# A change to a kernel

A Trainium2 kernel in raw Bass. Each change is traced through the code before it is run; then its result is given, and at the end why.

## The inputs

From the reference program:

~~~python
kernel_name = 'mk_gnn_ffn_d4_gnn_r32_e10b88'
~~~

The reference program's inputs, by name, type and shape:

~~~text
x: float32 [3125, 256]
src: int32 [53125]
dst: int32 [53125]
edge_attr_8: float32 [53125, 8]
edge_weight: float32 [53125]
L0_gnn_W: float32 [4, 256, 64]
L0_gnn_a_src: float32 [4, 64, 1]
L0_gnn_a_dst: float32 [4, 64, 1]
L0_ffn_router_w: float32 [8, 256]
L0_ffn_w1: float32 [8, 256, 256]
L0_ffn_b1: float32 [8, 256]
L0_ffn_w2: float32 [8, 256, 256]
L0_ffn_b2: float32 [8, 256]
L1_gnn_W_rel: float32 [256, 256]
L1_gnn_b_rel: float32 [256]
L1_gnn_W_root: float32 [256, 256]
L1_gnn_gamma: float32 [256]
L1_gnn_beta: float32 [256]
L1_ffn_W1: float32 [256, 1024]
L1_ffn_b1: float32 [1024]
L1_ffn_Wg: float32 [1024, 8]
L1_ffn_bg: float32 [8]
L1_ffn_Wd: float32 [8, 1024, 256]
L1_ffn_bd: float32 [8, 256]
L2_gnn_W1: float32 [256, 256]
L2_gnn_as1: float32 [256]
L2_gnn_ad1: float32 [256]
L2_gnn_b1: float32 [256]
L2_gnn_W2: float32 [256, 256]
L2_gnn_as2: float32 [256]
L2_gnn_ad2: float32 [256]
L2_gnn_b2: float32 [256]
L2_gnn_W3: float32 [256, 256]
L2_gnn_as3: float32 [256]
L2_gnn_ad3: float32 [256]
L2_gnn_b3: float32 [256]
L2_ffn_Wr: float32 [256, 8]
L2_ffn_br: float32 [8]
L2_ffn_ln_g: float32 [8, 256]
L2_ffn_ln_b: float32 [8, 256]
L2_ffn_W1: float32 [8, 256, 1024]
L2_ffn_b1: float32 [8, 1024]
L2_ffn_W2: float32 [8, 1024, 256]
L2_ffn_b2: float32 [8, 256]
L3_gnn_c1_w1: float32 [256, 256]
L3_gnn_c1_b1: float32 [256]
L3_gnn_c1_w2: float32 [256, 256]
L3_gnn_c1_b2: float32 [256]
L3_gnn_c1_g: float32 [256]
L3_gnn_c1_b: float32 [256]
L3_gnn_bn1_g: float32 [256]
L3_gnn_bn1_b: float32 [256]
L3_gnn_c2_w1: float32 [256, 256]
L3_gnn_c2_b1: float32 [256]
L3_gnn_c2_w2: float32 [256, 256]
L3_gnn_c2_b2: float32 [256]
L3_gnn_c2_g: float32 [256]
L3_gnn_c2_b: float32 [256]
L3_gnn_bn2_g: float32 [256]
L3_gnn_bn2_b: float32 [256]
L3_ffn_Wr: float32 [256, 8]
L3_ffn_br: float32 [8]
L3_ffn_W1: float32 [8, 256, 512]
L3_ffn_b1: float32 [8, 512]
L3_ffn_W2: float32 [8, 512, 256]
L3_ffn_b2: float32 [8, 256]
L3_ffn_gamma: float32 [256]
L3_ffn_beta: float32 [256]
~~~

## The kernel

This version passes the check below. Parts that the changes do not touch are left out, as marked.

~~~python
from contextlib import ExitStack
import concourse.bass as bass
from concourse import mybir
F32 = mybir.dt.float32
BF16 = mybir.dt.bfloat16
I32 = mybir.dt.int32
I16 = mybir.dt.int16
U16 = mybir.dt.uint16
ALU = mybir.AluOpType
ACT = mybir.ActivationFunctionType
AX_X = mybir.AxisListType.X
RMAX = bass.bass_isa.ReduceOp.max
N, E, C = 3125, 53125, 256
P = 125
T = N // P
CH = E // P
# ... lines 17 to 23 left out
R_CH = CH // T
ROUNDS = CH // R_CH
WIN = 160
# ... lines 27 to 39 left out
    count = 0
# ... lines 41 to 54 left out
    def sb(self, name, shape, dt=F32):
        return self.stack.enter_context(self.nc.sbuf_tensor(self.tag + name, shape, dt))
    def psum(self, name, shape, dt=F32):
        return self.stack.enter_context(self.nc.psum_tensor(self.tag + name, shape, dt))
    def sem(self, name):
        self.sems.append(self.nc.alloc_semaphore(self.tag + name))
        return self.sems[-1]
# ... lines 62 to 64 left out
    def __init__(self, eng, sem, base=0):
        self.eng, self.sem, self.base, self.n = eng, sem, base, 0
# ... lines 67 to 70 left out
def tile(t):
    return bass.ds(t, 1)
# ... lines 73 to 76 left out
class Graph:
    def __init__(self, nc, stack):
        def sb(name, shape, dt=F32):
            return stack.enter_context(nc.sbuf_tensor(name, shape, dt))
# ... lines 81 to 87 left out
        self.ones = sb("ones", [128, P])
        self.range = sb("chunk_range", [P, 2, 3, 32], I32)
        self.windows = sb("windows", [P, 3, 32], I32)
        self.tiles = sb("group_tiles", [P, 3, 32], I32)
# ... lines 92 to 95 left out
        before = eng.value_load(own[:, 2, tile(j)], min_val=0, max_val=most * T)
        return rounds, before
    def chunks_of(self, eng, j, spans=True):
        first = eng.value_load(self.range[0:1, int(spans), 0, tile(j)], min_val=0, max_val=CH - 1)
        return first, *self.rounds_of(eng, j, spans)
    def tiles_of(self, eng, r):
        first = eng.value_load(self.tiles[0:1, 0, tile(r)], min_val=0, max_val=T - 1)
        count = eng.value_load(self.tiles[0:1, 1, tile(r)], min_val=1, max_val=T)
        before = eng.value_load(self.tiles[0:1, 2, tile(r)], min_val=0, max_val=T * ROUNDS)
        return first, count, before
    def windows_of(self, eng, r):
        most = -(-N // WIN)
        first = eng.value_load(self.windows[0:1, 0, tile(r)], min_val=0, max_val=N - 1)
        count = eng.value_load(self.windows[0:1, 1, tile(r)], min_val=1, max_val=most)
        before = eng.value_load(self.windows[0:1, 2, tile(r)], min_val=0, max_val=most * ROUNDS)
        return first, count, before
def window_at(nc, first, w):
    at = nc.s_assert_within(first + w * WIN, 0, N - 1, skip_runtime_bounds_check_because="a round's last window starts at or before its last destination")
    return bass.ds(at, WIN)
def tile_at(nc, first, q):
    return nc.s_assert_within(first + q, 0, T - 1, skip_runtime_bounds_check_because="the tiles of a group end at its last tile")
def visit_after(nc, g, eng, r, q, count):
    r = nc.s_assert_within(r + (q + 1) // count, 0, ROUNDS, skip_runtime_bounds_check_because="the visits of a group end with it")
    first = eng.value_load(g.tiles[0:1, 0, tile(r)], min_val=0, max_val=T - 1)
    return r, tile_at(nc, first, (q + 1) % count)
def turn_of(nc, v):
    return bass.ds(nc.s_assert_within(v % 2, 0, 1, skip_runtime_bounds_check_because="a remainder by two"), 1)
def chunk_at(nc, first, i, u=U):
    return nc.s_assert_within(first + i * u, 0, CH - 1, skip_runtime_bounds_check_because="the rounds of a tile start at or before its last chunk")
def load_graph(nc, g, src, dst, weight, x, X):
    with Phase(nc) as ph:
# ... lines 127 to 131 left out
        ends = ph.sb("ends", [P, 2, CH])
# ... lines 133 to 162 left out
        def _(pool):
# ... lines 164 to 171 left out
            pool.partition_all_reduce(ends_all[:], ends[:], P, RMAX).then_inc(joined, 1)
# ... lines 173 to 181 left out
        def _(dve):
# ... lines 183 to 194 left out
            dve.sem_inc(ends_ready, 1)
# ... lines 196 to 205 left out
            dve.sem_inc(reached, 1)
# ... lines 207 to 268 left out
    then(dve.scalar_tensor_tensor(out=var[:], in0=diff[:], scalar=0.25, in1=var[:], op0=ALU.mult, op1=ALU.add))
# ... lines 270 to 274 left out
def normalize(nc, g, X, XT, XN=None, unit_rows=False, twice=False, table=None):
    with Phase(nc) as ph:
# ... lines 277 to 340 left out
        def _(act):
            act.sem_inc(slot_kept, GT)
            act.sem_inc(kept, GT)
# ... lines 344 to 348 left out
            with act.Fori(0, NG) as i:
                for k in range(GT):
                    if XN is not None:
                        act.wait_ge(slot_ready, i * GT + k + 1)
                        act.activation(XN[:, tile(i * GT + k), :].rearrange("p a c -> p (a c)"), slot[:, k], ACT.Copy,
                                       scale=inv[:, tile(i * GT + k)] if twice else 1.0).then_inc(slot_kept, 1)
# ... lines 355 to 358 left out
        def _(pe):
            pe.sem_inc(slot_turned, GT)
# ... lines 361 to 368 left out
def project(nc, g, XT, weight, out, bias=None, relu=False, table=None, fold=(), att=None):
# ... lines 370 to 372 left out
    with Phase(nc) as ph:
# ... lines 374 to 389 left out
        def _(sp):
            sp.dma_start(w[:, :, 0:width], weight.rearrange("(h p) n -> p h n", p=128)).then_inc(loaded, 16)
            if bias is not None:
                sp.dma_start(b_row[:], bias).then_inc(loaded, 16)
            for n, (_, v) in enumerate(fold):
                sp.dma_start(vec[:, n], v.partition_broadcast(128)).then_inc(loaded, 16)
            if table:
                with sp.Fori(0, NG) as i:
                    sp.wait_ge(kept, (i + 2) * GT)
                    for dram, lo, n in table:
                        sp.dma_start(dram[bass.ds(i * GN, GN), :].rearrange("(t p) c -> p t c", p=P),
                                     out[:, bass.ds(i * GT, GT), lo:lo + n]).then_inc(stored, 16)
                sp.wait_ge(stored, 16 * NG * len(table))
        @block.vector
        def _(dve):
            dve.wait_ge(loaded, 16 * n_loads)
            then = Steps(dve, folded)
            at = width
# ... lines 408 to 420 left out
        def _(pe):
            pe.sem_inc(multiplied, GT)
# ... lines 423 to 436 left out
        def _(act):
            act.sem_inc(kept, GT)
            with act.Fori(0, NG) as i:
                for k in range(GT):
                    act.wait_ge(multiplied, (i + 1) * GT + k + 1)
                    act.activation(out[:, tile(i * GT + k), :].rearrange("p a c -> p (a c)"), acc[:, k, 0:full],
                                   ACT.Relu if relu else ACT.Copy).then_inc(kept, 1)
def supply_indices(nc, g, eng, index, index_ready, free, copy):
    def span(j):
        first, rounds, before = g.chunks_of(eng, j)
        with eng.Fori(0, rounds) as i:
            c = chunk_at(nc, first, i)
            for k in range(U):
                eng.wait_ge(free[k], before + i)
                copy(index[:, k:k + 1], g.src[:, bass.ds(c + k, 1)]).then_inc(index_ready, 1)
    with eng.Fori(0, SPANS_N) as j:
        span(j)
def gather_messages(g, pool, table, message, message_ready, index, index_ready):
    total = pool.value_load(g.range[0:1, 1, 2, SPANS_N:SPANS_N + 1], min_val=SPANS_N, max_val=-(-CH // U) * SPANS_N)
    with pool.Fori(0, total) as i:
        for k in range(U):
            pool.wait_ge(index_ready, i * U + k + 1)
# ... lines 459 to 461 left out
def aggregate(nc, g, table, AT):
    with Phase(nc) as ph:
# ... lines 464 to 467 left out
        index_ready = ph.sem("index_ready")
        message_ready = [ph.sem(f"message_ready{k}") for k in range(R_CH)]
        spread_ready = ph.sem("spread_ready")
        used = [ph.sem(f"used{k}") for k in range(R_CH)]
# ... lines 472 to 474 left out
        def _(act):
            with act.Fori(0, ROUNDS) as r:
                before = g.windows_of(act, r)[2]
                for k in range(R_CH):
                    act.wait_ge(used[k], before)
                    act.copy(index[:, k:k + 1], g.src[:, bass.ds(r * R_CH + k, 1)]).then_inc(index_ready, 1)
        @block.gpsimd
        def _(pool):
            with pool.Fori(0, ROUNDS) as r:
                for k in range(R_CH):
                    pool.wait_ge(index_ready, r * R_CH + k + 1)
# ... lines 486 to 489 left out
        def _(dve):
            dve.memset(AT[:], 0.0).then_inc(added, 1)
            with dve.Fori(0, ROUNDS) as r:
                first, count, before = g.windows_of(dve, r)
                with dve.Fori(0, count) as w:
                    window = window_at(nc, first, w)
                    for k in range(R_CH):
                        dve.wait_ge(used[k], before + w)
                        dve.tensor_scalar(spread[:, k], g.iota[:, window], g.dstf[:, bass.ds(r * R_CH + k, 1)],
                                          g.weight[:, bass.ds(r * R_CH + k, 1)], ALU.is_equal, ALU.mult).then_inc(spread_ready, 1)
                    dve.wait_ge(used[R_CH - 1], before + w + 1)
# ... lines 501 to 504 left out
        def _(pe):
            with pe.Fori(0, ROUNDS) as r:
                first, count, before = g.windows_of(pe, r)
                with pe.Fori(0, count) as w:
                    pe.wait_ge(added, before + w + 1)
                    for k in range(R_CH):
                        pe.wait_ge(spread_ready, (before + w) * R_CH + k + 1)
                        pe.wait_ge(message_ready[k], r * 16 + 16)
                        for h in range(KH):
                            last = pe.matmul(acc[:, h, 0:WIN], message[:, k, h * 128:(h + 1) * 128], spread[:, k],
                                             start=(k == 0), stop=(k == R_CH - 1))
                        last.then_inc(used[k], 1)
def finite(g, lo, hi):
    return g.iota[:, lo:hi].bitcast(BF16)
def count_edges(nc, g, counts, expert_rows):
    with Phase(nc) as ph:
        srcf = ph.sb("srcf", [P, CH + PAD])
        from_ = ph.sb("from", [P, UC, N], BF16)
        to = ph.sb("to", [P, UC, P], BF16)
        zero16 = ph.sb("zero16", [P, P], BF16)
# ... lines 525 to 528 left out
        setup = ph.sem("setup")
# ... lines 530 to 538 left out
        def _(dve):
            dve.tensor_copy(srcf[:], g.src[:]).then_inc(setup, 1)
            dve.tensor_copy(ident16[:], g.ident[0:P, 0:P]).then_inc(setup, 1)
            dve.memset(zero16[:], 0.0).then_inc(setup, 1)
            dve.memset(has_loop[:, 0:LOOPED], 1.0).then_inc(setup, 1)
            dve.memset(has_loop[:, LOOPED:T], 0.0).then_inc(setup, 1)
            dve.wait_ge(setup, 5)
            with dve.Fori(0, T) as j:
                first, rounds, before = g.chunks_of(dve, j, spans=False)
                with dve.Fori(0, rounds) as i:
                    c = chunk_at(nc, first, i, UC)
                    for k in range(UC):
                        dve.wait_ge(used[k], before + i)
                        dve.tensor_scalar(to[:, k], g.iota[:, nodes(j)], g.dstf[:, bass.ds(c + k, 1)], None,
                                          ALU.is_equal).then_inc(ready, 1)
                        dve.tensor_scalar(from_[:, k], g.iota[:, 0:N], srcf[:, bass.ds(c + k, 1)], None,
                                          ALU.is_equal).then_inc(ready, 1)
# ... lines 556 to 559 left out
        def _(pe):
            pe.wait_ge(setup, 5)
            with pe.Fori(0, T) as j:
                rounds, before = g.rounds_of(pe, j, spans=False)
                pe.wait_ge(tile_kept, j)
                for b, (lo, hi) in enumerate(SPANS):
                    pe.matmul(acc[:, b, 0:hi - lo], zero16[:], finite(g, lo, hi), start=True, stop=False)
                pe.nop(nofuse=True)
                with pe.Fori(0, rounds) as i:
                    for k in range(UC):
                        pe.wait_ge(ready, (before + i) * (2 * UC) + 2 * k + 2)
                        for b, (lo, hi) in enumerate(SPANS):
                            last = pe.matmul(acc[:, b, 0:hi - lo], to[:, k], from_[:, k, lo:hi], start=False, stop=False)
                        last.then_inc(used[k], 1)
                for b, (lo, hi) in enumerate(SPANS):
                    last = pe.matmul(acc[:, b, 0:hi - lo], zero16[:], finite(g, lo, hi), start=False, stop=True)
                last.then_inc(tile_done, 1)
        @block.scalar
        def _(act):
            with act.Fori(0, T) as j:
                act.wait_ge(tile_done, j + 1)
                act.wait_ge(stored, j * 16)
                for b, (lo, hi) in enumerate(SPANS):
                    last = act.activation(total[:, lo:hi], acc[:, b, 0:hi - lo], ACT.Copy)
# ... lines 584 to 595 left out
PARTS_OF = 3
PIECES = ((0, 5), (5, 4), (9, 4), (13, 4))
def attend_edges(nc, g, table, a_dst, dst_flat, dst_row, X):
    W = C + HEADS
    GE = R_CH * P
    AW = PARTS_OF * HEADS
    NP = len(PIECES)
# ... lines 603 to 611 stand in the diff
        index = ph.sb("index", [P, 2, R_CH], I32)
        message = ph.sb("message", [P, 2, R_CH, W])
        dst_all = ph.sb("dst_all", [128, 2, GE], I16)
        from_dst = ph.sb("from_dst", [P, 2, GE], BF16)
        spread = ph.sb("spread", [P, R_CH, P])
        logit = ph.sb("logit", [P, R_CH, HEADS])
# ... lines 618 to 630 left out
        row_made = ph.sem("row_made")
        row_stored = ph.sem("row_stored")
        counted = ph.sem("counted")
        setup = ph.sem("setup")
        step = ph.sem("step")
# ... lines 636 to 641 stand in the diff
        term_ready = ph.sem("term_ready")
        term_used = ph.sem("term_used")
        part_ready = ph.sem("part_ready")
        turned = ph.sem("turned")
# ... lines 646 to 648 left out
        raised = ph.sem("raised")
        scaled = ph.sem("scaled")
        spread_ready = ph.sem("spread_ready")
        spread_used = ph.sem("spread_used")
# ... lines 653 to 659 stand in the diff
        STEPS = 5
        def over_groups(eng, one):
            with eng.Fori(0, ROUNDS // 2) as i:
                for m in range(2):
                    one(i * 2 + m, i, m)
# ... lines 665 to 696 stand in the diff
                act.activation(message[:, m, :, C:W], logit[:], ACT.Exp, bias=minus[:, 0:1]).then_inc(raised, 1)
                with act.Fori(0, count) as q:
                    act.wait_ge(change_ready, before + q + 1)
# ... lines 700 to 711 stand in the diff
            act.activation(peak_of[:], peak_of[:], ACT.Exp, bias=minus[:, 0:1]).then_inc(last_done, 1)
# ... lines 713 to 729 stand in the diff
                then(dve.tensor_copy(a_part[:, :, n], value[:]))
                if n < PARTS_OF - 1:
                    then(dve.tensor_tensor(rest[:], value[:], a_part[:, :, n], ALU.subtract))
# ... lines 733 to 762 stand in the diff
                dve.wait_ge(term_used, r + 3)
                dve.wait_ge(landed[m], (i + 1) * (16 * R_CH))
                then(dve.tensor_tensor(logit[:], logit[:], message[:, m, :, C:W], ALU.add))
                then(dve.scalar_tensor_tensor(out=logit[:], in0=logit[:], scalar=0.2, in1=logit[:], op0=ALU.mult, op1=ALU.max))
                then(dve.tensor_tensor(logit[:], logit[:], g.weight[:, bass.ds(r * R_CH, R_CH)].unsqueeze(2).to_broadcast([P, R_CH, HEADS]), ALU.mult))
                dve.tensor_reduce(part_max[:], logit[:].rearrange("p k h -> p (k h)"), AX_X, ALU.max).then_inc(part_ready, 1)
                dve.wait_ge(turned, r + 1)
                then(dve.tensor_reduce(top[:, 1:2], small[0:1, 0:P], AX_X, ALU.max))
                dve.tensor_tensor(top[:, 0:1], top[:, 0:1], top[:, 1:2], ALU.max).then_inc(top_ready, 1)
                dve.wait_ge(peak_ready, r + 1)
                dve.tensor_scalar(minus[:], small[:, 256:257], -1.0, None, ALU.mult).then_inc(logit_ready, 1)
                then(dve.tensor_copy(peak[:], small[:, 256:257]))
                dve.wait_ge(raised, r + 1)
                for lo, n in PIECES:
# ... lines 777 to 782 stand in the diff
                    dve.wait_ge(factor_ready, v + 1)
                    dve.tensor_scalar(change[:], peak_of[:, tile(t)], peak[:, 0:1], None, ALU.subtract).then_inc(change_ready, 1)
                    after, t_after = visit_after(nc, g, dve, r, q, count)
                    spreads(after, t_after, v + 1)
                    dve.wait_ge(change_ready, v + 1)
                    dve.wait_ge(factor_ready, v + 2)
                    dve.wait_ge(spread_used, v * NP + 2 * NP)
                    dve.tensor_tensor(peak_of[:, tile(t)], peak_of[:, tile(t)], peak[:, 0:1], ALU.max).then_inc(visit_added, 1)
                    o = total[:, tile(t), :].rearrange("p a c -> p (a c)")
                    dve.scalar_tensor_tensor(out=o, in0=o, scalar=factor[:, 0:1], in1=acc[:, turn_of(nc, v), 0:W].rearrange("p a c -> p (a c)"),
# ... lines 793 to 805 stand in the diff
            f = peak_of[:].unsqueeze(2).to_broadcast([P, T, HEADS])
            then(dve.tensor_tensor(den[:], total[:, :, C:W], f, ALU.mult))
            then(dve.tensor_scalar(den[:], den[:], 1e-10, None, ALU.add))
            then(dve.reciprocal(den[:], den[:]))
            then(dve.tensor_tensor(den[:], den[:], f, ALU.mult))
            o = total[:, :, 0:C].rearrange("p t (h o) -> p t h o", h=HEADS)
            then(dve.tensor_tensor(o, o, den[:].unsqueeze(3).to_broadcast([P, T, HEADS, HO]), ALU.mult))
# ... lines 813 to 824 stand in the diff
                    one_of = from_dst[:, turn_of(nc, before + q)].rearrange("p a e -> p (a e)")
                    for k in range(R_CH):
                        last = pe.matmul(at[:, k * AW:(k + 1) * AW], one_of[:, k * P:(k + 1) * P],
                                         a_part[:, tile(t)].rearrange("p a n h -> p (a n h)"), start=False, stop=False)
                    last.then_inc(from_used, 1)
                pe.matmul(at, zero16[:, 0:P], zero16[:], start=False, stop=True).then_inc(term_ready, 1)
            def one(r, i, m, more=True):
                if more:
                    terms(r + 1, 1 - m)
                first, count, before = g.tiles_of(pe, r)
                pe.wait_ge(part_ready, r + 1)
                pe.transpose(small[0:1, 0:P], part_max[:], g.ident[0:P, 0:P]).then_inc(turned, 1)
                pe.wait_ge(top_ready, r + 1)
                pe.matmul(small[:, 256:257], g.ones[0:1, 0:P], top[:, 0:1], start=True, stop=True).then_inc(peak_ready, 1)
                with pe.Fori(0, count) as q:
                    v = before + q
                    at = acc[:, turn_of(nc, v), 0:W].rearrange("p a c -> p (a c)")
                    pe.wait_ge(visit_added, v * 2 + 1)
                    for s, (lo, n) in enumerate(PIECES):
                        pe.wait_ge(spread_ready, v * NP + s + 1)
                        pe.wait_ge(scaled, r * NP + s + 1)
                        for k in range(lo, lo + n):
                            last = pe.matmul(at, spread[:, k], message[:, m, k], start=(k == 0), stop=(k == R_CH - 1))
                        last.then_inc(spread_used, 1)
            terms(0, 0)
            over_groups(pe, one)
            one(ROUNDS - 1, ROUNDS // 2, 0, more=False)
# ... lines 852 to 859 left out
def first_largest(dve, then, values, order, pick, key, peak, n_rows):
    full = [values.shape[0], n_rows, values.shape[-1]]
    then(dve.tensor_reduce(peak, values, AX_X, ALU.max))
    then(dve.tensor_tensor(pick, values, peak.unsqueeze(2).to_broadcast(full), ALU.is_equal))
    then(dve.tensor_tensor(pick, pick, order, ALU.mult))
    then(dve.tensor_reduce(key, pick, AX_X, ALU.max))
    then(dve.tensor_tensor(pick, order, key.unsqueeze(2).to_broadcast(full), ALU.is_equal))
# ... lines 867 to 908 left out
def place(nc, g, picks, slot, plan):
    K = len(picks)
    MORE = N // UN
    with Phase(nc) as ph:
# ... lines 913 to 936 left out
        def _(pe):
# ... lines 938 to 940 left out
            pe.matmul(acc[:, 1, 0:T * NX], g.ones[0:P, :], both[:].rearrange("p t e -> p (t e)"), start=True, stop=True).then_inc(counted, 1)
        @block.vector
        def _(dve):
# ... lines 944 to 948 left out
            dve.sem_inc(picked, 1)
# ... lines 950 to 980 left out
def deal_rows(nc, XN, slot, K, dealt):
    with Phase(nc) as ph:
        index = ph.sb("index", [P, GT, K], I32)
        sent = ph.sb("sent", [P, GT, C])
        index_ready = ph.sem("index_ready")
# ... lines 986 to 989 left out
        def _(dve):
            with dve.Fori(0, NG) as i:
                for t in range(GT):
                    dve.wait_ge(stored[t], i * (16 * K))
                    dve.tensor_copy(index[:, t], slot[:, tile(i * GT + t), 0:K].rearrange("p a k -> p (a k)")).then_inc(index_ready, 1)
# ... lines 995 to 1001 left out
        def _(pool):
            with pool.Fori(0, NG) as i:
                for t in range(GT):
                    pool.wait_ge(index_ready, i * GT + t + 1)
# ... lines 1006 to 1012 left out
def collect_rows(nc, made, slot, weight, K, X, keep=None):
    R = GT * K
    BLOCKS = [(k, first, count) for k in range(K) for first, count in PARTS]
    with Phase(nc) as ph:
        index = ph.sb("index", [P, K, GT], I32)
        got = ph.sb("got", [P, R, C])
        index_ready = ph.sem("index_ready")
# ... lines 1020 to 1024 left out
        def _(act):
            with act.Fori(0, NG) as i:
                for k, first, count in BLOCKS:
                    act.wait_ge(used, i * R + k * GT + first + count)
                    act.copy(index[:, k, first:first + count],
                             slot[:, bass.ds(i * GT + first, count), k:k + 1].rearrange("p t a -> p (t a)")).then_inc(index_ready, 1)
        @block.gpsimd
        def _(pool):
            with pool.Fori(0, NG) as i:
                for n, (k, first, count) in enumerate(BLOCKS):
                    pool.wait_ge(index_ready, i * len(BLOCKS) + n + 1)
# ... lines 1036 to 1040 left out
        def _(dve):
            dve.sem_inc(used, R)
# ... lines 1043 to 1054 left out
def experts_on_units(nc, g, dealt, made, plan, w1, b1, w2, b2, hidden, gain=None, offset=None):
    HC = hidden // 128
    one_up = w1.shape[0] == 1
    with Phase(nc) as ph:
# ... lines 1059 to 1151 left out
        def _(act):
            act.dma_start(rows_in[:], unit_rows(dealt, 0)).then_inc(rows_loaded, 16)
            def expert(e, s, q, units, before):
                act.wait_ge(loaded[s], (q + 1) * 16 * n_loads)
                act.nop(nofuse=True)
                with act.Fori(0, units) as i:
# ... lines 1158 to 1162 left out
                    for h in range(KH):
                        if gain is not None:
                            act.activation(xT[:, h], turned[:, h * UN:(h + 1) * UN], ACT.Identity, bias=offset_s[:, s, h:h + 1],
                                           scale=gain_s[:, s, h:h + 1]).then_inc(xT_ready, 1)
# ... lines 1167 to 1169 left out
                    for c in range(HC):
                        act.wait_ge(up_done, v * HC + c + 1)
                        act.activation(hid[:, c], up[:, c % 4, 0:UN], ACT.Gelu, bias=b1s[:, s, c:c + 1]).then_inc(hid_ready, 1)
            over_experts(act, expert)
        @block.vector
        def _(dve):
            def expert(e, s, q, units, before):
# ... lines 1177 to 1186 left out
                dve.sem_inc(slot_free[s], 1)
# ... lines 1188 to 1201 left out
def experts(nc, g, XT, share, out, w1, b1, w2, hidden, gain=None, offset=None, pairs=4, choose=None):
    HC = hidden // 128
    with Phase(nc) as ph:
# ... lines 1205 to 1272 left out
        def _(act):
            with act.Fori(0, pairs) as q:
                for s in range(2):
# ... lines 1276 to 1279 left out
                    with act.Fori(0, NG) as i:
# ... lines 1281 to 1283 left out
                        for first, count in PARTS:
                            for c in range(HC):
                                act.wait_ge(up_done, unit * UP + n + 1)
                                act.activation(hid[:, c, first * P:(first + count) * P], up[:, n % 3, 0:count * P], ACT.Gelu,
                                               bias=b1s[:, s, c:c + 1]).then_inc(hid_ready, 1)
                                n += 1
        @block.vector
        def _(dve):
            with dve.Fori(0, pairs) as q:
                for s in range(2):
# ... lines 1294 to 1310 left out
                    dve.sem_inc(slot_free[s], 1)
def dense_features(nc, g, inputs, bias, out):
    M = len(inputs)
    with Phase(nc) as ph:
# ... lines 1315 to 1322 left out
        def _(sp):
            for m, (weight, _) in enumerate(inputs):
                sp.dma_start(w[:, m], weight.rearrange("(h p) n -> p h n", p=128)).then_inc(loaded, 16)
            sp.dma_start(b[:], bias).then_inc(loaded, 16)
# ... lines 1327 to 1340 left out
        def _(act):
            act.sem_inc(kept, 4)
            act.wait_ge(loaded, 16 * (M + 1))
            with act.Fori(0, NG) as i:
                for n in range(4):
                    o, (first, count) = n // 2, PARTS[n % 2]
                    act.wait_ge(multiplied, i * 4 + n + 1)
                    act.activation(out[:, o, nodes(i * GT + first, count)], acc[:, n, 0:count * P], ACT.Identity,
                                   bias=b[:, o:o + 1]).then_inc(kept, 1)
def norm_over_nodes(nc, g, F, gamma, beta, relu, add=None):
    with Phase(nc) as ph:
# ... lines 1352 to 1357 left out
        scale = ph.sb("scale", [128, KH])
# ... lines 1359 to 1397 left out
        def _(act):
# ... lines 1399 to 1405 left out
            for h in range(KH):
                act.activation(F[:, h], F[:, h], ACT.Relu if relu else ACT.Identity, bias=shift[:, h:h + 1],
                               scale=scale[:, h:h + 1]).then_inc(normed, 1)
# ... lines 1409 to 1440 left out
def hidden_logits(nc, g, XT, w1, b1, wg, bg, logits):
    hidden = w1.shape[-1]
    HC = hidden // 128
    with Phase(nc) as ph:
# ... lines 1445 to 1493 left out
        def _(act):
            act.wait_ge(loaded, 64)
            with act.Fori(0, NG) as i:
                for m, (first, count) in enumerate(PARTS):
                    act.wait_ge(gate_done, i * 2)
                    for c in range(HC):
                        act.wait_ge(up_done, i * UP + m * HC + c + 1)
                        act.activation(hid[:, m, c, 0:count * P], up[:, c % 4, 0:count * P], ACT.Gelu,
                                       bias=b1s[:, c:c + 1]).then_inc(hid_ready, 1)
# ... lines 1503 to 1514 left out
def attend_nodes(nc, g, counts, XT, weight, a_src, a_dst, bias, out):
    W = 6
    with Phase(nc) as ph:
# ... lines 1518 to 1531 left out
        count = ph.sb("count", [P, 3, N], U16)
# ... lines 1533 to 1568 left out
        def over_tiles(eng, one, begin=0):
# ... lines 1570 to 1574 left out
        def _(sp):
# ... lines 1576 to 1578 left out
            sp.dma_start(b_all[:], bias.partition_broadcast(P)).then_inc(loaded, 16)
            def one(t, i, k):
                sp.wait_ge(count_free, t + 1)
                sp.dma_start(count[:, k % 3], counts[nodes(t), :]).then_inc(count_ready[k % 3], 16)
            over_tiles(sp, one)
        @block.vector
        def _(dve):
            dve.sem_inc(count_free, 3)
            dve.sem_inc(acc_free, 2)
# ... lines 1588 to 1606 left out
            def mask(t, i, k, before=None):
                s = k % 2
                dve.wait_ge(count_ready[k % 3], (i * 2 + k // 3 + 1) * 16)
                dve.tensor_scalar(pen[:], count[:, k % 3], 0.0, -BIG, ALU.is_equal, ALU.mult).then_inc(pen_made, 1)
# ... lines 1611 to 1625 left out
            def one(t, i, k, begins=True, masks=True, ends=True):
                s = k % 2
                if begins:
                    leaky(t, k)
                if masks:
                    mask(t + 1, i, k + 1, before=t)
                dve.wait_ge(raised, t + 1)
                dve.tensor_tensor_reduce(out=e[:, s], in0=e[:, s], in1=count[:, k % 3], scale=1.0, scalar=0.0, op0=ALU.mult,
                                         op1=ALU.add, accum_out=den[:, s:s + 1]).then_inc(weighed, 1)
                dve.wait_ge(weighed, t + 1)
                dve.tensor_scalar(den[:, s:s + 1], den[:, s:s + 1], 1e-16, None, ALU.add).then_inc(count_free, 1)
                dve.wait_ge(count_free, t + 4)
                dve.reciprocal(den[:, s:s + 1], den[:, s:s + 1]).then_inc(den_ready, 1)
                if ends:
                    end(t - 1, k - 1, through=t)
# ... lines 1641 to 1662 left out
        def _(act):
            def spread_low(t, k):
                act.wait_ge(masked, t + 1)
                act.wait_ge(leaky_ready, t)
                act.activation(e_low[:], e[:, k % 2], ACT.Identity, bias=low[:, tile(t)], scale=0.2).then_inc(e_low_ready, 1)
            def exponents(t, k):
# ... lines 1669 to 1671 left out
                act.activation(e[:, s], e[:, s], ACT.Exp, bias=minus[:, s:s + 1]).then_inc(raised, 1)
# ... lines 1673 to 1679 left out
            def one(t, k, coming=2):
                keep(t, 0, 4)
                if coming > 0:
                    exponents(t + 1, k + 1)
                keep(t, 4, RUNS - 1)
                if coming > 1:
                    spread_low(t + 2, k + 2)
                keep(t, RUNS - 1, RUNS)
            for b, (lo, hi) in enumerate(SPANS):
                act.wait_ge(s_done, b + 1)
                act.activation(S[:, lo:hi], banks[b % GT][:, 0:hi - lo], ACT.Copy).then_inc(s_kept, 1)
            act.wait_ge(s_kept, len(SPANS))
            act.sem_inc(h_kept, GT)
# ... lines 1693 to 1711 left out
        def _(pe):
            pe.sem_inc(projected, GT)
# ... lines 1714 to 1728 left out
            def one(t, i, k):
                s = k % 2
                pe.wait_ge(weighed, t + 1)
                for r in range(RUNS):
                    pe.wait_ge(run_kept, t * RUNS + max(r - 3, 0))
                    for a in range(4 * r, min(4 * r + 4, T)):
                        last = pe.transpose(turned[:, r % 4, (a % 4) * P:(a % 4 + 1) * P], e[:, s, a * P:(a + 1) * P], g.ident[0:P, 0:P])
                    last.then_inc(run_turned, 1)
                pe.wait_ge(acc_free, t + 1)
                for r in range(RUNS):
                    pe.wait_ge(run_kept, t * RUNS + r + 1)
                    for a in range(4 * r, min(4 * r + 4, T)):
                        last = pe.matmul(acc[:, s, 0:C], eT[:, r % 4, a % 4], H[:, a, 0:C], start=(a == 0), stop=(a == T - 1))
                    last.then_inc(run_used, 1)
            over_tiles(pe, one)
def gelu_rows(nc, g, R, XT=None, X=None):
    with Phase(nc) as ph:
# ... lines 1746 to 1757 left out
        if XT is not None:
            @block.tensor
            def _(pe):
                pe.sem_inc(slot_turned, GT)
# ... lines 1762 to 1769 left out
            def _(dve):
                dve.sem_inc(kept, GT)
# ... lines 1772 to 1776 left out
        else:
            @block.vector
            def _(dve):
                dve.sem_inc(slot_turned, GT)
# ... lines 1781 to 1786 left out
def route_whole(nc, g, XT, weight, bias, number, share):
    with Phase(nc) as ph:
# ... lines 1789 to 1816 left out
        def _(sp):
            sp.dma_start(w[:], weight.rearrange("(h p) n -> p h n", p=128)).then_inc(loaded, 16)
            sp.dma_start(b[:, 0], bias).then_inc(loaded, 16)
# ... lines 1820 to 1823 left out
        def _(pe):
# ... lines 1825 to 1830 left out
            pe.matmul(acc[:, 64:66], g.ones[0:1, :], top2[:, 0], start=True, stop=True).then_inc(multiplied, 1)
# ... lines 1832 to 1837 left out
        def _(dve):
# ... lines 1839 to 1864 left out
            dve.sem_inc(top_ready, 1)
            dve.wait_ge(multiplied, 2)
            then(dve.tensor_copy(share[:], acc[:, 64:66].unsqueeze(1).to_broadcast([P, T, 2])))
def route_biases(nc, g, number, share, bias, out):
    with Phase(nc) as ph:
# ... lines 1870 to 1874 left out
        def _(sp):
            for n in range(2):
                e = sp.value_load(number[0:1, n:n + 1], min_val=0, max_val=NX - 1)
                sp.dma_start(b[:, n], bias[bass.ds(e, 1), :].rearrange("a c -> (a c)").partition_broadcast(P)).then_inc(loaded, 16)
# ... lines 1879 to 1885 left out
def add_layer_norm(nc, g, R, gamma, beta, X, result):
    with Phase(nc) as ph:
# ... lines 1888 to 1921 left out
        def _(act):
# ... lines 1923 to 1925 left out
            with act.Fori(0, NG) as i:
                for k in range(GT):
                    t = i * GT + k
                    o = R[:, tile(t), :].rearrange("p a c -> p (a c)")
                    act.activation(o, o, ACT.Identity, bias=minus[:, tile(t)], scale=rstd[:, tile(t)]).then_inc(normed, 1)
        @block.vector
        def _(dve):
# ... lines 1933 to 1941 left out
            dve.sem_inc(scales_ready, 1)
# ... lines 1943 to 2000 left out
def build(nc, arrays, begin=0, end=8):
    d = {name: nc.dram_tensor("in_" + name, a.shape, mybir.dt.from_np(a.dtype), kind="ExternalInput").ap()
         for name, a in arrays.items()}
# ... lines 2004 to 2010 stand in the diff
        X = top.enter_context(nc.sbuf_tensor("X", [P, T, C], F32))
        XT = top.enter_context(nc.sbuf_tensor("XT", [128, KH, N], F32))
        g = Graph(nc, top)
        load_graph(nc, g, d["src"], d["dst"], d["edge_weight"], d["x"], X)
        if begin <= 0 < end:
            normalize(nc, g, X, XT)
            with ExitStack() as st:
# ... lines 2018 to 2022 left out
                attend_edges(nc, g, edge_table, a_dst, d["dst_flat"], dst_row, X)
# ... lines 2024 to 2060 left out
        if begin <= 5 < end:
            with ExitStack() as st:
# ... lines 2063 to 2065 left out
                project(nc, g, XT, d["L2_ffn_Wr"], logits, bias=d["L2_ffn_br"])
                sparse_experts(nc, g, logits, XN, X, scratch, K=2, hidden=4 * C, w1=d["L2_ffn_W1"], b1=d["L2_ffn_b1"],
                               w2=d["L2_ffn_W2"], b2=d["L2_ffn_b2"], gain=d["L2_ffn_ln_g"], offset=d["L2_ffn_ln_b"])
        if begin <= 6 < end:
            with ExitStack() as st:
# ... lines 2071 to 2073 left out
                for n in "12":
                    c = "L3_gnn_c" + n
                    with ExitStack() as s2:
                        H = s2.enter_context(nc.sbuf_tensor("H3" + n, [P, T, C], F32))
                        project(nc, g, XT if n == "1" else F, d[c + "_w1"], H, bias=d[c + "_b1"], relu=True, table=((table, 0, C),))
# ... lines 2079 to 2083 left out
        if begin <= 7 < end:
            with ExitStack() as st:
# ... lines 2086 to 2091 left out
                experts(nc, g, XT, share, XN, d["L3_ffn_W1"], d["L3_ffn_b1"], d["L3_ffn_W2"], 2 * C, pairs=1,
                        choose=lambda eng, s: eng.value_load(number[0:1, s:s + 1], min_val=0, max_val=NX - 1))
# ... lines 2094 to 2102 left out
~~~

## The check

Each version is built for the chip and then run in the instruction-level simulator with its race detector on. The run must end, and the outputs must be finite and agree with the reference within bounds. A version can fail by a data race, a semaphore race, a deadlock, NaN or inf, wrong values, a read of memory that it has not written, or a refusal by the build. The simulator fills memory that was never written with NaN and refuses most reads of bytes that still belong to an earlier tile. The race detector takes semaphore waits and drains, with what follows from them, as order. Queue order serves between TensorE's matmuls and transposes, except in the row-tile case below; on another engine it does not order a compute instruction's write after an earlier compute instruction's read, whatever the distance. It also counts as data races, when nothing orders them, two engines on one PSUM bank and 32-partition quadrant, reads included; two matmuls from different row tiles of one tiling mode into one bank and quadrant; and two Pool instructions in which different Q7 cores both read or both write the same 16 partitions, the cores being counted from each operand's start partition. A wait on an engine's compute instruction covers its earlier compute instructions. Most reads of SBUF or PSUM bytes last written under another tensor's name are refused, padding included.

## Change 1, to the kernel above

~~~diff
--- before.py
+++ after.py
@@ -603,9 +603,9 @@
     with Phase(nc) as ph:
         own = ph.sb("own", [P, CH], I32)
         own16 = ph.sb("own16", [P, CH], I16)
-        blank = ph.sb("blank", [P, R_CH], I16)
         node_i = ph.sb("node_i", [P, T], I32)
         node = ph.sb("node", [P, T])
+        far = ph.sb("far", [P, GE], BF16)
         rest = ph.sb("rest", [P, T, HEADS])
         a_part = ph.sb("a_part", [P, T, PARTS_OF, HEADS], BF16)
         zero16 = ph.sb("zero16", [P, R_CH * AW], BF16)
@@ -636,6 +636,7 @@
         index_ready = ph.sem("index_ready")
         landed = [ph.sem(f"landed{m}") for m in range(2)]
         dst_loaded = [ph.sem(f"dst_loaded{m}") for m in range(2)]
+        far_ready = ph.sem("far_ready")
         from_ready = ph.sem("from_ready")
         from_used = ph.sem("from_used")
         ends_done = ph.sem("ends_done")
@@ -653,7 +654,6 @@
         change_ready = ph.sem("change_ready")
         factor_ready = ph.sem("factor_ready")
         visit_added = ph.sem("visit_added")
-        group_done = ph.sem("group_done")
         last_ready = ph.sem("last_ready")
         last_done = ph.sem("last_done")
         block = ph.block()
@@ -665,32 +665,53 @@
         @block.gpsimd
         def _(pool):
             pool.iota(node_i[:], pattern=[[P, T]], base=0, channel_multiplier=1).then_inc(counted, 1)
-            def one(r, i, m):
-                pool.wait_ge(index_ready, r + 1)
-                pool.wait_ge(group_done, r + 1)
-                pool.nop(nofuse=True)
-                for k in range(R_CH):
+            def rows_of(r, m, lo, n):
+                for k in range(lo, lo + n):
                     pool.indirect_dma_start(message[:, m, k, :], None, table,
                                             bass.IndirectOffsetOnAxis(ap=index[:, m, k:k + 1], axis=0)).then_inc(landed[m], 16)
-            over_groups(pool, one)
-            one(ROUNDS - 1, ROUNDS // 2, 0)
+            def one(r, m):
+                pool.wait_ge(index_ready, r + 1)
+                ended = pool.value_load(g.tiles[0:1, 2, tile(r - 1)], min_val=1, max_val=T * ROUNDS)
+                for s, (lo, n) in enumerate(PIECES):
+                    pool.wait_ge(spread_used, ended * NP + s + 1)
+                    pool.nop(nofuse=True)
+                    rows_of(r, m, lo, n)
+            for m in range(2):
+                pool.wait_ge(index_ready, m + 1)
+                pool.nop(nofuse=True)
+                rows_of(m, m, 0, R_CH)
+            with pool.Fori(1, ROUNDS // 2) as i:
+                for m in range(2):
+                    one(i * 2 + m, m)
+            one(ROUNDS - 1, 0)
         @block.sync
         def _(sp):
             sp.dma_start(own[:], dst_flat).then_inc(own_loaded, 16)
-            sp.wait_ge(row_made, 2)
+            sp.wait_ge(row_made, 1)
             sp.dma_start(dst_row[0:E].rearrange("(p c) -> p c", p=P), own16[:]).then_inc(row_stored, 16)
-            sp.dma_start(dst_row[E:E + GE].rearrange("(p c) -> p c", p=P), blank[:]).then_inc(row_stored, 16)
-            sp.wait_ge(row_stored, 32)
+            sp.wait_ge(row_stored, 16)
             def one(r, i, m):
                 sp.wait_ge(ends_done, r + 1)
                 sp.dma_start(dst_all[:, m], dst_row[bass.ds(r * GE, GE)].partition_broadcast(128)).then_inc(dst_loaded[m], 16)
             over_groups(sp, one)
-            for m in range(2):
-                one(ROUNDS - 1 + m, ROUNDS // 2, m)
+            one(ROUNDS - 1, ROUNDS // 2, 0)
         @block.scalar
         def _(act):
             def indices(r, m):
                 act.copy(index[:, m], g.src[:, bass.ds(r * R_CH, R_CH)]).then_inc(index_ready, 1)
+            def ends(r, t, v):
+                act.wait_ge(from_used, v + 1)
+                act.activation(far[:], dst_all[0:P, turn_of(nc, r)].rearrange("p a e -> p (a e)"), ACT.Abs, bias=node[:, tile(t)]).then_inc(far_ready, 1)
+                act.wait_ge(far_ready, v + 1)
+                act.activation(from_dst[:, turn_of(nc, v)].rearrange("p a e -> p (a e)"), far[:], ACT.Relu, scale=-1.0,
+                               bias=g.ones[0:P, 0:1]).then_inc(from_ready, 1)
+                act.wait_ge(from_ready, v + 1)
+            def ends_of(r, m, i):
+                first, count, before = g.tiles_of(act, r)
+                act.wait_ge(dst_loaded[m], i * 16 + 16)
+                with act.Fori(0, count) as q:
+                    ends(r, tile_at(nc, first, q), before + q)
+                act.sem_inc(ends_done, 1)
             def exponents(r, m):
                 _, count, before = g.tiles_of(act, r)
                 act.wait_ge(logit_ready, r + 1)
@@ -700,12 +721,15 @@
                     act.wait_ge(visit_added, (before + q) * 2 + 3)
                     act.activation(factor[:], change[:], ACT.Exp).then_inc(factor_ready, 1)
             def one(r, i, m):
+                ends_of(r + 1, 1 - m, i + m)
                 act.wait_ge(landed[m], (i + 1) * (16 * R_CH))
                 act.nop(nofuse=True)
                 indices(r + 2, m)
                 exponents(r, m)
             for m in range(2):
                 indices(m, m)
+            act.wait_ge(setup, 2)
+            ends_of(0, 0, 0)
             over_groups(act, one)
             exponents(ROUNDS - 1, 0)
             act.wait_ge(last_ready, 1)
@@ -713,17 +737,17 @@
         @block.vector
         def _(dve):
             then = Steps(dve, setup)
-            dve.sem_inc(from_used, 1)
+            dve.sem_inc(from_used, 2)
             dve.sem_inc(spread_used, NP)
             dve.sem_inc(ends_done, 2)
             dve.sem_inc(term_used, 2)
             dve.sem_inc(visit_added, 3)
             dve.sem_inc(factor_ready, 1)
-            dve.memset(blank[:], 0).then_inc(row_made, 1)
             dve.wait_ge(own_loaded, 16)
             dve.tensor_copy(own16[:], own[:]).then_inc(row_made, 1)
             dve.wait_ge(counted, 1)
             then(dve.tensor_copy(node[:], node_i[:]))
+            then(dve.tensor_scalar(node[:], node[:], -1.0, None, ALU.mult))
             then(dve.memset(zero16[:], 0.0))
             for n in range(PARTS_OF):
                 value = a_dst if n == 0 else rest
@@ -733,30 +757,14 @@
             then(dve.memset(total[:], 0.0))
             then(dve.memset(peak_of[:], -BIG))
             then(dve.memset(top[:], -BIG))
-            def ends(r, t, v):
-                dve.tensor_scalar(from_dst[:, turn_of(nc, v)].rearrange("p a e -> p (a e)"),
-                                  dst_all[0:P, turn_of(nc, r)].rearrange("p a e -> p (a e)"), node[:, tile(t)], None, ALU.is_equal).then_inc(from_ready, 1)
-            def ends_after(r):
-                _, count, before = g.tiles_of(dve, r)
-                with dve.Fori(0, count) as q:
-                    dve.wait_ge(from_used, before + q + 1)
-                    after, t = visit_after(nc, g, dve, r, q, count)
-                    ends(after, t, before + q + 1)
-                dve.wait_ge(from_ready, before + count + 1)
-                dve.sem_inc(ends_done, 1)
             def spreads(r, t, v):
                 for s, (lo, n) in enumerate(PIECES):
                     dve.wait_ge(spread_used, v * NP + s + 1)
                     dve.tensor_tensor(spread[:, lo:lo + n], g.iota[:, nodes(t)].unsqueeze(1).to_broadcast([P, n, P]),
                                       g.dstf[:, bass.ds(r * R_CH + lo, n)].unsqueeze(2).to_broadcast([P, n, P]),
                                       ALU.is_equal).then_inc(spread_ready, 1)
-            def one(r, i, m, more=True):
+            def one(r, i, m):
                 then = Steps(dve, step, r * STEPS)
-                if more:
-                    dve.wait_ge(dst_loaded[1 - m], (i + m + 1) * 16)
-                    dve.wait_ge(dst_loaded[m], (i + 2) * 16)
-                    ends_after(r + 1)
-                first, count, before = g.tiles_of(dve, r)
                 dve.wait_ge(term_ready, r + 1)
                 dve.tensor_reduce(logit[:], term[:, m, 0:R_CH * AW].rearrange("p (k n h) -> p k h n", k=R_CH, n=PARTS_OF),
                                   AX_X, ALU.add).then_inc(term_used, 1)
@@ -777,6 +785,7 @@
                     rows_of = message[:, m, lo:lo + n]
                     o = rows_of[:, :, 0:C].rearrange("p k (h o) -> p k h o", h=HEADS)
                     dve.tensor_tensor(o, o, rows_of[:, :, C:W].unsqueeze(3).to_broadcast([P, n, HEADS, HO]), ALU.mult).then_inc(scaled, 1)
+                first, count, before = g.tiles_of(dve, r)
                 with dve.Fori(0, count) as q:
                     t = tile_at(nc, first, q)
                     v = before + q
@@ -793,13 +802,9 @@
                                              op0=ALU.mult, op1=ALU.add).then_inc(visit_added, 1)
                     dve.wait_ge(visit_added, v * 2 + 5)
             first, count, before = g.tiles_of(dve, 0)
-            dve.wait_ge(dst_loaded[0], 16)
-            dve.wait_ge(dst_loaded[1], 16)
-            ends(0, first, 0)
-            ends_after(0)
             spreads(0, first, 0)
             over_groups(dve, one)
-            one(ROUNDS - 1, ROUNDS // 2, 0, more=False)
+            one(ROUNDS - 1, ROUNDS // 2, 0)
             dve.sem_inc(last_ready, 1)
             dve.wait_ge(last_done, 1)
             then = Steps(dve, step, ROUNDS * STEPS)
@@ -813,12 +818,12 @@
             then(dve.tensor_tensor(X[:], X[:], total[:, :, 0:C], ALU.add))
         @block.tensor
         def _(pe):
-            pe.wait_ge(setup, 4 + 2 * PARTS_OF)
+            pe.wait_ge(setup, 5 + 2 * PARTS_OF)
             def terms(r, m):
                 first, count, before = g.tiles_of(pe, r)
                 at = term[:, m, 0:R_CH * AW]
                 pe.wait_ge(term_used, r + 1)
-                pe.matmul(at, zero16[:, 0:P], zero16[:], start=True, stop=False).then_inc(group_done, 1)
+                pe.matmul(at, zero16[:, 0:P], zero16[:], start=True, stop=False)
                 with pe.Fori(0, count) as q:
                     t = tile_at(nc, first, q)
                     pe.wait_ge(from_ready, before + q + 1)
@@ -2004,7 +2009,7 @@
     result = nc.dram_tensor("out", (N, C), F32, kind="ExternalOutput").ap()
     table = nc.dram_tensor("node_table", (N, C), F32, kind="Internal").ap()
     edge_table = nc.dram_tensor("edge_table", (N, C + HEADS), F32, kind="Internal").ap()
-    dst_row = nc.dram_tensor("dst_row", (E + R_CH * P,), I16, kind="Internal").ap()
+    dst_row = nc.dram_tensor("dst_row", (E,), I16, kind="Internal").ap()
     scratch = tuple(nc.dram_tensor(name, ((UNITS_MOST + 1) * UN, C), F32, kind="Internal").ap() for name in ("dealt", "made"))
     counts = nc.dram_tensor("edge_counts", (N, N), U16, kind="Internal").ap()
     with ExitStack() as top:
~~~

### Trace

1. Diff, hunk by hunk.
- Buffers: `blank` goes; `far` [P, GE] BF16 comes.
- Semaphores: `far_ready` comes; `group_done` goes.
- Pool: gathers into `message` are split by `PIECES`, gated by `index_ready` and `spread_used`; slots 0 and 1 are filled up front.
- SP: `row_made` 1, `row_stored` 16, no load past round 24.
- ACT: builds `from_dst` through `far`, and increments `ends_done`.
- DVE: `from_used` starts at 2, `node` is negated, `ends` and its waits go.
- PE: `setup` wait is 5 + 2*PARTS_OF, the `group_done` increment goes.
- DRAM `dst_row` shrinks to E.

2. Numbers: T = 25, CH = 425, R_CH = 17, ROUNDS = 25, GE = 2125, NP = 4, and pieces 5+4+4+4 = 17.

3. `far` costs 2125*2 = 4250 bytes per partition and `blank` frees 34. The growth is small and the total cannot be formed here.

4. SP path. `row_made` is raised once now, by the copy into `own16`, so the wait for 1 covers the data stored. One store gives 16. The largest load is round 24: 24*2125 + 2125 = 53125 = E, inside the smaller `dst_row`. No trip asks for round 25.

5. Does ACT's `setup` 2 cover `node`? Steps on `setup`: copy of `node_i` is 1, the negation is 2. The negation follows `then`, whose body is left out, but every `then` chain rests on it incrementing and waiting. PE's 11: node 2, zero16 3, three copies and two subtractions 8, total 9, peak_of 10, top 11. This agrees with 5 + 6.

6. Values. `Abs` gives |dst - node|; `node` is p + 125*t, negated in fp32. BF16 rounding may move a large distance such as 3001, but zero stays 0 and a nonzero integer never rounds below 1. `Relu` of 1 - far is then 1 for equality and 0 elsewhere. The biases are fp32 [P,1] slices, with `g.ones` as the 1 (it already broadcasts `top` by matmul). The Trainium skill gives ACTIVATE as func(scale*in + bias), in fp32, with per-partition bias pointers and Relu and Abs as filler in every table set. SBUF int16 in and BF16 out raise no PSUM write rule.

7. Slots of `from_dst`: could ACT write while PE reads? Visit v waits `from_used` v+1. Values: v=0 needs 1 and v=1 needs 2, both from DVE's increment of 2; v=2 needs 3, so PE has finished visit 0, the last user of slot 0. In general 2 + (v-1) = v+1. PE waits `from_ready` v+1, raised by the Relu itself. Both directions are ordered.

8. `far` is one buffer on one engine, where queue order does not serve. Relu v waits `far_ready` v+1 after Abs v. Before Abs v+1, `act.wait_ge(from_ready, v + 1)` orders the write after Relu's read. Closed by those two waits.

9. `dst_all`: load r waits `ends_done` r+1. The start is 2, so rounds 0 and 1 load at once; round 2 needs 3, meaning `ends_of(0)`; round 24 needs 25, meaning ends of 0..22. The increment on ACT follows waits that cover every Abs read. ACT's own waits: round 1 at `dst_loaded[1]` 16, round 2 at `dst_loaded[0]` 32 (i+m = 1), round 24 at i = 11, m = 1: 12*16+16 = 208, the thirteenth load of slot 0. Two loads of one slot are never in flight together, so the warning on shared DMA semaphores is respected.

10. Pool refill. Does `ended` count the right visits? `tiles[2, r-1]` is visits before group r-1, thus through group r-2, the last user of the slot. Visit v, piece s brings `spread_used` to NP + v*NP + s+1; with v = ended-1 that is ended*NP + s+1, exactly the wait. For r=2 with group 0 of one visit: waits 5, 6, 7, 8; start 4, PE adds one per piece. `min_val=1` holds because group 0 has at least one visit.

11. Other users of the slot: could DVE or ACT still touch the rows? PE's piece waits `scaled`, which comes after DVE's logit read and after `raised` from ACT's Exp. With one visit, DVE may still scale piece s+1 while piece s is refilled, but those are other rows. The chain scaled, spread_used covers piece s itself.

12. Index and landing. `indices(r+2, m)` overwrites `index[:, m]` after `landed[m]` reaches (i+1)*272, all 17 gathers of round r. The next gathers on that semaphore need `index_ready` r+3, raised after that wait, so no partial count of a later round can fill an earlier one. Pool's last `one(24, 0)` needs 25; ACT gives 2 + 24 = 26. The prologue writes fresh slots and waits `index_ready` 1 and 2; dropping `group_done` there loses nothing.

13. Deadlock question. ACT's order is ends(r+1), landed(r), indices(r+2), exponents(r). PE's order is terms(r+1), then softmax peak and visits of r. First trip: ends(0) runs two visits ahead, PE terms(0) drains it; ends(1) pairs with terms(1), whose `term_used` 2 is the start value. terms(2) needs 3, from DVE's reduce of round 0, which comes before any ACT dependence of round 0. Middle trip, r=10: ACT finishes exponents(9) on DVE and PE progress, which needs only terms(10), already fed by ends(10). Then ends(11) and terms(11) run together. Pool round 12 needs visits of 10, and its landing is awaited only in round 12. Last trip: r=23 gives ends(24), then exponents(24) with no further ends. No cycle.

14. DVE lost waits on `dst_loaded` and `from_used`. Did another access lean on them? `logit` rewrite: `raised` of the prior round. `part_max`: `turned`. `top`: `peak_ready`. `minus`: `raised`. `small`: PE waits `part_ready`, which covers DVE's earlier reads. `peak`: the final `visit_added` wait. `then` calls per round are still 5 = STEPS. Nothing leaned on the removed block.

15. Semaphores with two incrementers: `from_used`, `ends_done`, `spread_used` and `factor_ready` are seeded by DVE before `setup`, and PE and ACT increment only after waiting on `setup`, so seeds come first.

16. Weighing: the riskiest new access is the piecewise refill of `message` while PE still runs later pieces of round r-2; `pool.wait_ge(spread_used, ended * NP + s + 1)` closes it exactly. Next is the single `far`, closed by `from_ready`. No fault follows from the printed lines; the forecast is a pass, with some doubt left for operand checks of the builder.

Verdict before the run: it passes the check (chance of passing: 85 in 100).

### Result

The version passed the check. It also gave the right result on a Trainium2 chip.

## Why change 1 passed

A near version failed with a semaphore race:

~~~text
SemaphoreRace: Pool (I-3328) clears semaphore 110:p4_dst_loaded1 from 208 to 0 but is not ordered after these increments of it, which may then land after it:
  SP (I-1342) (incremented it to 208)
~~~

From that version to this one:

~~~diff
--- before.py
+++ after.py
@@ -604,5 +604,4 @@
         own = ph.sb("own", [P, CH], I32)
         own16 = ph.sb("own16", [P, CH], I16)
-        blank = ph.sb("blank", [P, R_CH], I16)
         node_i = ph.sb("node_i", [P, T], I32)
         node = ph.sb("node", [P, T])
@@ -689,14 +688,12 @@
         def _(sp):
             sp.dma_start(own[:], dst_flat).then_inc(own_loaded, 16)
-            sp.wait_ge(row_made, 2)
+            sp.wait_ge(row_made, 1)
             sp.dma_start(dst_row[0:E].rearrange("(p c) -> p c", p=P), own16[:]).then_inc(row_stored, 16)
-            sp.dma_start(dst_row[E:E + GE].rearrange("(p c) -> p c", p=P), blank[:]).then_inc(row_stored, 16)
-            sp.wait_ge(row_stored, 32)
+            sp.wait_ge(row_stored, 16)
             def one(r, i, m):
                 sp.wait_ge(ends_done, r + 1)
                 sp.dma_start(dst_all[:, m], dst_row[bass.ds(r * GE, GE)].partition_broadcast(128)).then_inc(dst_loaded[m], 16)
             over_groups(sp, one)
-            for m in range(2):
-                one(ROUNDS - 1 + m, ROUNDS // 2, m)
+            one(ROUNDS - 1, ROUNDS // 2, 0)
         @block.scalar
         def _(act):
@@ -747,5 +744,4 @@
             dve.sem_inc(visit_added, 3)
             dve.sem_inc(factor_ready, 1)
-            dve.memset(blank[:], 0).then_inc(row_made, 1)
             dve.wait_ge(own_loaded, 16)
             dve.tensor_copy(own16[:], own[:]).then_inc(row_made, 1)
@@ -2014,5 +2010,5 @@
     table = nc.dram_tensor("node_table", (N, C), F32, kind="Internal").ap()
     edge_table = nc.dram_tensor("edge_table", (N, C + HEADS), F32, kind="Internal").ap()
-    dst_row = nc.dram_tensor("dst_row", (E + R_CH * P,), I16, kind="Internal").ap()
+    dst_row = nc.dram_tensor("dst_row", (E,), I16, kind="Internal").ap()
     scratch = tuple(nc.dram_tensor(name, ((UNITS_MOST + 1) * UN, C), F32, kind="Internal").ap() for name in ("dealt", "made"))
     counts = nc.dram_tensor("edge_counts", (N, N), U16, kind="Internal").ap()
~~~

The easiest place to break was the end of the SP queue. The increment of the last DMA on that queue needs a wait that reaches its full count before the phase clears the semaphore.

In this version `one(ROUNDS - 1, ROUNDS // 2, 0)` is SP's last load. `dst_loaded[1]` takes rounds 1, 3, ..., 23: 12 loads, 192. ACT's `act.wait_ge(dst_loaded[m], i * 16 + 16)` reaches 192 for that slot (i = 11). `dst_loaded[0]` takes 13 loads, 208, also waited for.

The near version kept `for m in range(2):` with `one(ROUNDS - 1 + m, ROUNDS // 2, m)`. That adds round 25 to slot 1: 208, which no printed wait asks for. The message names it: SP (I-1342) increments `dst_loaded1` to 208, and Pool (I-3328) clears it from 208 to 0 unordered. The rule comes from the message. The Trainium skill's DMA page supports it: only the full count shows that the data landed.

The kernel before the change also issued that load, but its DVE waited `(i + 2) * 16`, 208 at i = 11, m = 1. Moving `ends` to ACT dropped that wait.

The early refill of `message` holds by `pool.wait_ge(spread_used, ended * NP + s + 1)`.

The trace in hindsight. Step 4 decided it: "No trip asks for round 25" is right, and so is step 9's "thirteenth load of slot 0" (13 × 16 = 208). Both were used for bounds and overlapping loads. The trace did not count slot 1's 12 loads against its last wait, 192, nor ask what orders the last increments before the clear, so the near version's fault was not tested. Step 5 rested on the left-out body of `then`; steps 3 and 16 left the space sum and operand checks open. The run settles these: it built and gave correct values on the simulator and the chip. The refill in steps 10 and 11 was closed with the right line.

To carry over. When waits on a DMA semaphore move to another engine, count the increments per slot against the largest value still waited for. A prefetch on SP whose data is no longer read can leave, if its wait goes too, an increment that nothing orders before the semaphore is cleared.
